# Rebalancing engines in the chunked sequence-block kernel: layernorm apply and the fp16 activation part moved to the Scalar engine, convolutions run in interleaved pairs

A Trainium2 kernel in raw Bass, reviewed for correctness before it was run.

## The reference

~~~python
import numpy as np
import jax
import jax.numpy as jnp
def _softmax(x, axis=-1):
    return jax.nn.softmax(x, axis=axis)
def _gelu(x):
    return jax.nn.gelu(x, approximate=True)
def _silu(x):
    return jax.nn.silu(x)
def _sigmoid(x):
    return jax.nn.sigmoid(x)
def _layernorm(x, axis=-1, eps=1e-05):
    m = jnp.mean(x, axis=axis, keepdims=True)
    v = jnp.var(x, axis=axis, keepdims=True)
    return (x - m) / jnp.sqrt(v + eps)
def _scatter_add(tgt, idx, src, axis=0):
    return tgt.at[idx].add(src)
def _segment_sum(src, seg, n):
    return jax.ops.segment_sum(src, seg, n)
kernel_name = 'mk_seq_postln_d1_jaxref_r2_486bb3'
def setup_inputs(seed: int=0):
    np.random.seed(seed)
    _w = jnp.asarray
    def _L0_attn_setup():
        import jax, jax.numpy as jnp
        import numpy as np
        D_MODEL = 512
        D_STATE = 16
        D_CONV = 4
        EXPAND = 2
        E = EXPAND * D_MODEL
        B, L = (4, 2048)
        key = jax.random.key(seed)
        ks = jax.random.split(key, 8)
        x = jax.random.normal(ks[0], (B, L, D_MODEL), dtype=jnp.float32)
        W_in = jax.random.normal(ks[1], (D_MODEL, 2 * E), dtype=jnp.float32) * 0.02
        b_in = jnp.zeros((2 * E,), dtype=jnp.float32)
        conv_w = jax.random.normal(ks[2], (E, 1, D_CONV), dtype=jnp.float32) * 0.1
        conv_b = jnp.zeros((E,), dtype=jnp.float32)
        A = jax.random.normal(ks[3], (E, D_STATE), dtype=jnp.float32) * 0.01
        C = jax.random.normal(ks[4], (E, D_STATE), dtype=jnp.float32) * 0.01
        Dp = jnp.ones((E,), dtype=jnp.float32) * 0.01
        W_out = jax.random.normal(ks[5], (E, D_MODEL), dtype=jnp.float32) * 0.02
        b_out = jnp.zeros((D_MODEL,), dtype=jnp.float32)
        return {'x': x, 'W_in': W_in, 'b_in': b_in, 'conv_w': conv_w, 'conv_b': conv_b, 'A': A, 'C': C, 'Dp': Dp, 'W_out': W_out, 'b_out': b_out}
    _L0_attn_in = _L0_attn_setup()
    def _L0_ffn_setup():
        import jax, jax.numpy as jnp
        import numpy as np
        B, S, H, F, G = (8, 1024, 512, 2048, 128)
        EPS = 1e-05
        def _dequant(q, scales, g):
            K, N = q.shape
            w = (q.astype(jnp.float32) - 128.0).reshape(K // g, g, N) * scales[:, None, :]
            return w.reshape(K, N)
        key = jax.random.key(seed)
        ks = jax.random.split(key, 8)
        x = jax.random.normal(ks[0], (B, S, H), dtype=jnp.float32)
        ln_gamma = jnp.ones((H,), jnp.float32)
        ln_beta = jnp.zeros((H,), jnp.float32)
        fc1_q = jax.random.randint(ks[1], (H, F), 0, 128, dtype=jnp.int32)
        fc2_q = jax.random.randint(ks[2], (F, H), 0, 128, dtype=jnp.int32)
        fc1_scales = jax.random.uniform(ks[3], (H // G, F), jnp.float32) * 0.02 + 0.001
        fc2_scales = jax.random.uniform(ks[4], (F // G, H), jnp.float32) * 0.02 + 0.001
        fc1_bias = jax.random.normal(ks[5], (F,), jnp.float32) * 0.02
        fc2_bias = jax.random.normal(ks[6], (H,), jnp.float32) * 0.02
        return {'x': x, 'ln_gamma': ln_gamma, 'ln_beta': ln_beta, 'fc1_q': fc1_q, 'fc1_scales': fc1_scales, 'fc1_bias': fc1_bias, 'fc2_q': fc2_q, 'fc2_scales': fc2_scales, 'fc2_bias': fc2_bias}
    _L0_ffn_in = _L0_ffn_setup()
    _d = {'L0_attn_x': _L0_attn_in['x'], 'L0_attn_W_in': _L0_attn_in['W_in'], 'L0_attn_b_in': _L0_attn_in['b_in'], 'L0_attn_conv_w': _L0_attn_in['conv_w'], 'L0_attn_conv_b': _L0_attn_in['conv_b'], 'L0_attn_A': _L0_attn_in['A'], 'L0_attn_C': _L0_attn_in['C'], 'L0_attn_Dp': _L0_attn_in['Dp'], 'L0_attn_W_out': _L0_attn_in['W_out'], 'L0_attn_b_out': _L0_attn_in['b_out'], 'L0_ffn_ln_gamma': _L0_ffn_in['ln_gamma'], 'L0_ffn_ln_beta': _L0_ffn_in['ln_beta'], 'L0_ffn_fc1_q': _L0_ffn_in['fc1_q'], 'L0_ffn_fc1_scales': _L0_ffn_in['fc1_scales'], 'L0_ffn_fc1_bias': _L0_ffn_in['fc1_bias'], 'L0_ffn_fc2_q': _L0_ffn_in['fc2_q'], 'L0_ffn_fc2_scales': _L0_ffn_in['fc2_scales'], 'L0_ffn_fc2_bias': _L0_ffn_in['fc2_bias']}
    _x0 = _d['L0_attn_x']
    _d['L0_attn_x'] = jax.random.normal(jax.random.fold_in(jax.random.key(seed), 1), (8, 1024, 512), dtype=_x0.dtype)
    del _x0
    return _d
def reference(L0_attn_x, L0_attn_W_in, L0_attn_b_in, L0_attn_conv_w, L0_attn_conv_b, L0_attn_A, L0_attn_C, L0_attn_Dp, L0_attn_W_out, L0_attn_b_out, L0_ffn_ln_gamma, L0_ffn_ln_beta, L0_ffn_fc1_q, L0_ffn_fc1_scales, L0_ffn_fc1_bias, L0_ffn_fc2_q, L0_ffn_fc2_scales, L0_ffn_fc2_bias):
    def _L0_attn_ref(x, W_in, b_in, conv_w, conv_b, A, C, Dp, W_out, b_out):
        import jax, jax.numpy as jnp
        import numpy as np
        D_MODEL = 512
        D_STATE = 16
        D_CONV = 4
        EXPAND = 2
        E = EXPAND * D_MODEL
        B, L = (4, 2048)
        Bb, Ll, _ = x.shape
        x_and_z = x @ W_in + b_in
        x_proj, z = jnp.split(x_and_z, 2, axis=-1)
        xc = jnp.transpose(x_proj, (0, 2, 1))
        xc = jax.lax.conv_general_dilated(xc, conv_w, window_strides=(1,), padding=[(D_CONV - 1, 0)], dimension_numbers=('NCH', 'OIH', 'NCH'), feature_group_count=E)
        x_conv = jnp.transpose(xc + conv_b[None, :, None], (0, 2, 1))
        def step(h, xt):
            h = jnp.tanh(xt @ A + h)
            yt = h @ C.T + Dp * xt
            return (h, yt)
        h0 = jnp.zeros((Bb, D_STATE), dtype=x.dtype)
        _, ys = jax.lax.scan(step, h0, jnp.transpose(x_conv, (1, 0, 2)))
        x_s4 = jnp.transpose(ys, (1, 0, 2))
        y = jax.nn.sigmoid(z) * x_s4
        return y @ W_out + b_out
    def _L0_ffn_ref(x, ln_gamma, ln_beta, fc1_q, fc1_scales, fc1_bias, fc2_q, fc2_scales, fc2_bias):
        import jax, jax.numpy as jnp
        import numpy as np
        B, S, H, F, G = (8, 1024, 512, 2048, 128)
        EPS = 1e-05
        def _dequant(q, scales, g):
            K, N = q.shape
            w = (q.astype(jnp.float32) - 128.0).reshape(K // g, g, N) * scales[:, None, :]
            return w.reshape(K, N)
        residual = x
        mu = jnp.mean(x, axis=-1, keepdims=True)
        var = jnp.mean(jnp.square(x - mu), axis=-1, keepdims=True)
        h = (x - mu) * jax.lax.rsqrt(var + EPS) * ln_gamma + ln_beta
        hf = h.reshape(-1, H)
        w1 = _dequant(fc1_q, fc1_scales, G)
        y = hf @ w1 + fc1_bias
        y = jax.nn.silu(y)
        w2 = _dequant(fc2_q, fc2_scales, G)
        z = y @ w2 + fc2_bias
        return residual + 0.5 * z.reshape(residual.shape)
    x = L0_attn_x
    x = _layernorm(x + _L0_attn_ref(x, L0_attn_W_in, L0_attn_b_in, L0_attn_conv_w, L0_attn_conv_b, L0_attn_A, L0_attn_C, L0_attn_Dp, L0_attn_W_out, L0_attn_b_out), axis=-1)
    x = _layernorm(x + _L0_ffn_ref(x, L0_ffn_ln_gamma, L0_ffn_ln_beta, L0_ffn_fc1_q, L0_ffn_fc1_scales, L0_ffn_fc1_bias, L0_ffn_fc2_q, L0_ffn_fc2_scales, L0_ffn_fc2_bias), axis=-1)
    return x
_drawn_inputs = setup_inputs
def setup_inputs(seed=0):
    import zlib
    import numpy as np
    out = dict(_drawn_inputs(seed))
    spreads = {'L0_attn_b_in': (0.0, 0.8),
     'L0_attn_conv_b': (0.0, 0.8),
     'L0_attn_Dp': (0.009999999776482582, 0.6),
     'L0_attn_b_out': (0.0, 0.388),
     'L0_ffn_ln_gamma': (1.0, 0.2),
     'L0_ffn_ln_beta': (0.0, 0.1)}
    factors = {'L0_attn_W_in': 8.0,
     'L0_attn_conv_w': 8.0,
     'L0_attn_A': 8.0,
     'L0_attn_C': 8.0,
     'L0_attn_W_out': 8.0,
     'L0_ffn_fc1_bias': 173.648,
     'L0_ffn_fc2_bias': 200.0}
    for name, (base, spread) in spreads.items():
        noise = np.random.default_rng([zlib.crc32(name.encode()), seed]).standard_normal(out[name].shape)
        drawn = base * np.exp(spread * noise) if base else spread * noise
        out[name] = jnp.asarray(drawn.astype(out[name].dtype))
    for name, factor in factors.items():
        out[name] = (out[name] * factor).astype(out[name].dtype)
    return out
~~~

## The kernel before

This version passed the check below.

Parts that the change does not touch are left out, as marked.

~~~python
from contextlib import ExitStack
import concourse.bass as bass
from concourse import mybir
F32 = mybir.dt.float32
F16 = mybir.dt.float16
I32 = mybir.dt.int32
ALU = mybir.AluOpType
ACT = mybir.ActivationFunctionType
P = 128
B, L, D = 8, 1024, 512
E, NS, KC = 1024, 16, 4
F, G = 2048, 128
T = 64
TOK = B * T
CHUNKS = L // T
TT = TOK // P
KD, KE, KF = D // P, E // P, F // P
PAD = KC - 1
W_SCALE = 64.0
C_SCALE = 16.0
GATE_SCALE = 2.0 * C_SCALE
EPS = 1e-5
COL_BIN = 0
COL_CW = COL_BIN + 2 * KE
COL_CB = COL_CW + KE * KC
COL_DP = COL_CB + KE
COL_GAM = COL_DP + KE
COL_BET = COL_GAM + KD
COL_B1 = COL_BET + KD
COL_S1 = COL_B1 + KF
NPAR = COL_S1 + KF * KD
STEP_U = 5
STEP_SEL = 6
STEP_CHAIN = 6
CHAIN_STEPS = 10
STEP_H = KF
LAG = 2
def chain_range(s):
    per = -(-T // CHAIN_STEPS)
    a = min(T, max(0, s - STEP_CHAIN) * per)
    return a, min(T, a + per) if STEP_CHAIN <= s < STEP_CHAIN + CHAIN_STEPS else a
def seq_block_kernel(nc, xT_d, x_d, win_d, wout_d, q1_d, q2_d, s2_d, par_d, bout_d, b2_d, a_d, ct_d,
                     selu_d, selh_d, ident_d, out_d):
    ctx = ExitStack()
    with ctx:
        def sb(name, shape, dt):
            return ctx.enter_context(nc.sbuf_tensor(name, shape, dt))
        def sem(name):
            return ctx.enter_context(nc.semaphore(name))
# ... lines 50 to 57 left out
        selh = sb("selh", [P, 2, B, 3 * NS], F16)
        ident = sb("ident", [P, P], F32)
        par = sb("par", [P, NPAR], F32)
        bz_half = sb("bz_half", [P, KE], F32)
        dp_sc = sb("dp_sc", [P, KE], F32)
        bout = sb("bout", [P, D], F32)
        b2h = sb("b2h", [P, D], F32)
        neg_half = sb("neg_half", [P, TT], F32)
        xT_raw = sb("xT_raw", [P, KD, TOK], F32)
        xT = sb("xT", [P, 2, KD, TOK], F16)
        xres = sb("xres", [P, TT, D], F32)
        xp = sb("xp", [P, KE, B, PAD + T], F32)
        conv_acc = sb("conv_acc", [P, B, T], F32)
        u_part = sb("u_part", [P, TOK], F32)
        u_sb = sb("u_sb", [P, T], F32)
        h_sb = sb("h_sb", [P, 1 + T], F32)
        h_hi = sb("h_hi", [P, T], F16)
        h_lo = sb("h_lo", [P, T], F16)
        h3 = sb("h3", [3 * NS, TOK], F16)
        x1 = sb("x1", [P, TT, D], F32)
        nrm = sb("nrm", [P, TT, D], F32)
        nT = sb("nT", [P, 2, KD, TOK], F16)
        stats = sb("stats", [P, 3, TT, 6], F32)
        mv = sb("mv", [P, 3, TT, 2], F32)
        veps = sb("veps", [P, 3, TT], F32)
        rstd = sb("rstd", [P, 3, TT], F32)
        fa = sb("fa", [P, 2, TOK], F32)
        ft = sb("ft", [P, 2, TOK], F32)
        fy = sb("fy", [P, 2, TOK], F32)
        ring = sb("ring", [P, 4, 2, TOK], F16)
        bank = [ctx.enter_context(nc.psum_tensor(f"bank{n}", [P, 512], F32)) for n in range(8)]
        acc_bank, work = bank[0:4], bank[4:8]
        s_par = sem("params_loaded")
        s_const = sem("consts_loaded")
        s_stage = [sem(f"stage_loaded{n}") for n in range(2)]
        s_scl = sem("scales_loaded")
        s_wconv = sem("weights_converted")
        s_wconv_hi = sem("weights_hi_part")
        s_w1 = sem("fc1_converted")
# ... lines 97 to 105 left out
        s_xp_ps = sem("xp_psum")
        s_xp = sem("xp_ready")
        s_conv = sem("conv_step")
        s_u_ps = sem("u_part_psum")
        s_upart = sem("u_part_ready")
# ... lines 111 to 120 left out
        s_v = sem("v_ready")
        s_y = sem("y_ready")
        s_yhi = sem("y_hi")
        s_ylo = sem("y_lo")
        s_ok = sem("out_proj_step")
        s_o_ps = sem("out_proj_psum")
        s_xb = sem("x_plus_bias")
        s_r = sem("residual_sum")
        s_st = [sem(f"ln{n}_stats") for n in range(3)]
        s_mv = [sem(f"ln{n}_meanvar") for n in range(3)]
        s_ve = [sem(f"ln{n}_vareps") for n in range(3)]
        s_rs = [sem(f"ln{n}_rstd") for n in range(3)]
        s_x1 = sem("x1_ready")
        s_n = sem("norm_ready")
        s_x1b = sem("x1_plus_bias")
        s_nt_ps = sem("normT_psum")
        s_nt = sem("normT_ready")
        s_nhi = sem("normT_hi")
        s_nlo = sem("normT_lo")
        s_p_ps = sem("fc1_group_psum")
        s_a0 = sem("fc1_group0")
        s_acc = sem("fc1_groups")
        s_silu = sem("silu_ready")
        s_ahi = sem("act_hi")
        s_alo = sem("act_lo")
        s_fk = sem("fc2_step")
        s_z2 = sem("fc2_psum")
        s_r2 = sem("residual2_sum")
        s_on = sem("out_ready")
        s_out = sem("out_stored")
        stage = [x1[:, :, :].rearrange("p a b -> p (a b)"), nrm[:, :, :].rearrange("p a b -> p (a b)")]
        scales = fa[:, :, :].rearrange("p a b -> p (a b)")
        def wait(eng, s, chunk, per, n):
            v = chunk * per + n
            if isinstance(v, int) and v <= 0:
                return
            eng.wait_ge(s, v)
        def col(c):
            return par[:, c:c + 1]
        def heads(ap):
            return ap.rearrange("p (b t) -> p b t", b=B)
        PIECES = [("win_x", 0), ("win_x", 1), ("win_z", 0), ("win_z", 1), ("wout", 0), ("wout", 1)] \
            + [("w1", g) for g in range(KD)] + [("w2", g) for g in range(4)]
        N_EARLY = 6
# ... lines 165 to 174 left out
        def stage_free(eng, n):
# ... lines 176 to 179 left out
            if kind == "w1":
                eng.wait_ge(s_w1, k + 1)
            elif kind == "w2":
                eng.wait_ge(s_deq, 6 * (k + 1))
            else:
                eng.wait_ge(s_wconv, m + 1)
        block = ctx.enter_context(nc.Block())
        @block.sync
        def _(sp):
# ... lines 189 to 192 left out
            def load_piece(n):
                kind, k = PIECES[n]
                stage_free(sp, n)
                dst = stage[n % 2]
                if kind in ("w1", "w2"):
                    dst = dst.bitcast(I32)
                src = stage_src(kind, k)
                if kind != "w1":
                    dst = dst.rearrange("p (a b) -> p a b", a=src.shape[1])
                sp.dma_start(dst, src).then_inc(s_stage[n % 2], 16)
            sp.dma_start(par[:, :], par_d).then_inc(s_par, 16)
            load_piece(0)
            load_xT(0)
            load_piece(1)
            for dst, src in ((a_sb[:, :, :], a_d), (selu[:, :, :], selu_d), (selh[:, :, :, :], selh_d),
                             (ct_raw[:, :], ct_d), (ident[:, :], ident_d), (bout[:, :], bout_d), (b2h[:, :], b2_d)):
                sp.dma_start(dst, src).then_inc(s_const, 16)
            load_x(0)
            for n in range(2, len(PIECES)):
                load_piece(n)
                if PIECES[n][0] == "w2":
                    for half in range(2):
# ... lines 215 to 217 left out
                        sp.dma_start(scales, s2_d[g * D:(g + 2) * D].partition_broadcast(P)).then_inc(s_scl, 16)
            def rnd(c, front, back, more):
                if more:
                    wait(sp, s_xhi, c, 4, 4)
# ... lines 222 to 224 left out
                if back:
                    if front:
                        wait(sp, s_r, c - 1, 4, 4)
                        load_x(c)
                    wait(sp, s_on, c - 1, 4, 4)
                    sp.dma_start(out_d[c - 1], x1[:, :, :]).then_inc(s_out, 16)
            rnd(0, True, False, True)
            with sp.Fori(1, CHUNKS - 1) as c:
# ... lines 233 to 237 left out
        def _(act):
# ... lines 239 to 243 left out
            def xp_evac(c, e):
                wait(act, s_xp_ps, c, 8, e + 1)
                wait(act, s_v, c - 1, 8, e + 1)
                nc.scalar.activation(xp[:, e, :, PAD:PAD + T], heads(work[e % 2][:, :]), ACT.Identity,
                                     bias=col(COL_BIN + e), scale=1.0 / W_SCALE).then_inc(s_xp, 1)
            def nT_evac(c, k):
                wait(act, s_nt_ps, c, 4, k + 1)
                if k >= 2:
                    wait(act, s_nlo, c, 4, k - 1)
                    wait(act, s_nhi, c, 4, k - 1)
                else:
                    wait(act, s_y, c, 8, 7 + k)
                nc.scalar.activation(ft[:, k % 2, :], work[2 + k % 2][:, :], ACT.Identity,
                                     bias=col(COL_BET + k), scale=col(COL_GAM + k)).then_inc(s_nt, 1)
            def fc1_first(c, s):
                wait(act, s_p_ps, c, 4 * KF, 4 * s + 1)
                if s >= 2:
                    wait(act, s_silu, c, KF, s - 1)
                nc.scalar.activation(fa[:, s % 2, :], work[0][:, :], ACT.Identity,
                                     bias=col(COL_B1 + s), scale=col(COL_S1 + KD * s)).then_inc(s_a0, 1)
            def silu(c, s):
                wait(act, s_acc, c, 3 * KF, 3 * s + 3)
                if s >= 2:
                    wait(act, s_alo, c, KF, s - 1)
                    wait(act, s_ahi, c, KF, s - 1)
                else:
                    wait(act, s_ylo, c, 8, 7 + s)
                    wait(act, s_yhi, c, 8, 7 + s)
                nc.scalar.activation(fy[:, s % 2, :], fa[:, s % 2, :], ACT.Silu).then_inc(s_silu, 1)
            def u_part_evac(c):
                wait(act, s_u_ps, c, 1, 1)
# ... lines 275 to 284 left out
            def h_step(c, t):
# ... lines 286 to 288 left out
                nc.scalar.activation(h_sb[:, t + 1:t + 2], h_sb[:, t:t + 1], ACT.Tanh,
                                     bias=u_sb[:, t:t + 1]).then_inc(s_h, 1)
            def h3_evac(c):
                wait(act, s_h_ps, c, 1, 1)
                wait(act, s_c_ps, c - 1, 8, 8)
                nc.scalar.activation(h3[:, :], work[3][0:3 * NS, :], ACT.Copy).then_inc(s_h3, 1)
            def gate_tanh(c, e):
                wait(act, s_z_ps, c, 8, e + 1)
                if e >= 2:
                    wait(act, s_y, c, 8, e - 1)
                else:
                    wait(act, s_nlo, c - 1, 4, 3 + e)
                    wait(act, s_nhi, c - 1, 4, 3 + e)
                nc.scalar.activation(ft[:, e % 2, :], work[e % 2][:, :], ACT.Tanh,
                                     bias=bz_half[:, e:e + 1], scale=0.5 / W_SCALE).then_inc(s_th, 1)
            def rnd(c, front, back, more):
                if front:
                    for e in range(KE):
                        xp_evac(c, e)
                if back:
                    for k in range(KD):
                        nT_evac(c - 1, k)
                for s in range(KF + LAG):
                    if front and s == STEP_U:
                        u_part_evac(c)
                    if front and s == STEP_SEL:
                        carry(c)
                        u_evac(c)
                    if front and s == STEP_H:
                        h3_evac(c)
                    if back and s < KF:
                        fc1_first(c - 1, s)
                    a, z = chain_range(s) if front else (0, 0)
                    half = a + (z - a) // 2
                    for t in range(a, half):
                        h_step(c, t)
                    if back and 1 <= s <= KF:
                        silu(c - 1, s - 1)
                    for t in range(half, z):
                        h_step(c, t)
                if front:
                    for e in range(KE):
                        gate_tanh(c, e)
                if more:
                    for k in range(KD):
                        x_hi(c + 1, k)
            nc.scalar.preload_act_table_set("silu_and_others")
            for k in range(KD):
                x_hi(0, k)
            act.wait_ge(s_par, 16)
            act.wait_ge(s_setup, 4)
            rnd(0, True, False, True)
            with act.Fori(1, CHUNKS - 1) as c:
                rnd(c, True, True, True)
            rnd(CHUNKS - 1, True, True, False)
            rnd(CHUNKS, False, True, False)
        @block.vector
        def _(dve):
# ... lines 347 to 351 left out
            def setup():
                dve.wait_ge(s_par, 16)
                nc.vector.tensor_scalar(bz_half[:, :], par[:, COL_BIN + KE:COL_BIN + 2 * KE], 0.5, None,
                                        ALU.mult).then_inc(s_setup, 1)
                nc.vector.memset(xp[:, :, :, 0:PAD], 0.0).then_inc(s_setup, 1)
                nc.vector.memset(h_sb[:, T:T + 1], 0.0).then_inc(s_setup, 1)
                nc.vector.tensor_scalar(dp_sc[:, :], par[:, COL_DP:COL_DP + KE], C_SCALE, None,
                                        ALU.mult).then_inc(s_setup, 1)
            def setup_ct():
                dve.wait_ge(s_const, 16 * 7)
                ct_link(nc.vector.tensor_scalar(ct3[:, :], ct_raw[:, :], C_SCALE, None, ALU.mult))
                dve.wait_ge(s_ct, 1)
                lo = slice(2 * NS, 3 * NS)
                ct_link(nc.vector.scalar_tensor_tensor(ct3[lo, :], ct_raw[lo, :], C_SCALE, ct3[lo, :],
                                                       ALU.mult, ALU.subtract))
            def split_piece(n):
                kind, k = PIECES[n]
                dve.wait_ge(s_stage[n % 2], 16 * (n // 2 + 1))
                if kind == "wout":
                    hi, lo = (wout[:, q, 4 * k:4 * k + 4, :] for q in range(2))
                    raw = stage[n % 2].rearrange("p (a b) -> p a b", a=4)
                else:
                    at = 0 if kind == "win_x" else E
                    hi, lo = (win[:, q, 2 * k:2 * k + 2, at:at + E] for q in range(2))
                    raw = stage[n % 2].rearrange("p (a b) -> p a b", a=2)
                n_conv[0] += 1
                nc.vector.tensor_scalar(hi, raw, W_SCALE, None, ALU.mult).then_inc(s_wconv_hi, 1)
                dve.wait_ge(s_wconv_hi, n_conv[0])
                nc.vector.scalar_tensor_tensor(lo, raw, W_SCALE, hi, ALU.mult, ALU.subtract)\
                    .then_inc(s_wconv, 1)
            def dequant_piece(n):
# ... lines 383 to 385 left out
                for half in range(2):
                    m = 2 * k + half
                    w = raw[:, half * 2 * D:(half + 1) * 2 * D]
                    dve.wait_ge(s_scl, 16 * (m + 1))
                    nc.vector.scalar_tensor_tensor(w, w.bitcast(I32), -128.0, scales, ALU.add, ALU.mult)\
                        .then_inc(s_deq, 1)
                    dve.wait_ge(s_deq, 3 * m + 1)
                    w = w.rearrange("p (a b) -> p a b", a=2)
                    hi, lo = (w2[:, q, 2 * m:2 * m + 2, :] for q in range(2))
                    nc.vector.tensor_scalar(hi, w, W_SCALE, None, ALU.mult).then_inc(s_deq, 1)
                    dve.wait_ge(s_deq, 3 * m + 2)
                    nc.vector.scalar_tensor_tensor(lo, w, W_SCALE, hi, ALU.mult, ALU.subtract)\
                        .then_inc(s_deq, 1)
            def x_lo(c, k):
                wait(dve, s_xhi, c, 4, k + 1)
                nc.vector.tensor_tensor(xT[:, 1, k, :], xT_raw[:, k, :], xT[:, 0, k, :], ALU.subtract)\
                    .then_inc(s_xlo, 1)
            def conv(c, e):
                x, per = xp[:, e], 5 * KE
                wait(dve, s_xp, c, 8, e + 1)
                wait(dve, s_conv, c, per, 5 * e)
                nc.vector.tensor_scalar(conv_acc[:, :, :], x[:, :, 0:T], col(COL_CW + KC * e), col(COL_CB + e),
                                        ALU.mult, ALU.add).then_inc(s_conv, 1)
                for j in range(1, KC - 1):
                    wait(dve, s_conv, c, per, 5 * e + j)
                    nc.vector.scalar_tensor_tensor(conv_acc[:, :, :], x[:, :, j:j + T], col(COL_CW + KC * e + j),
                                                   conv_acc[:, :, :], ALU.mult, ALU.add).then_inc(s_conv, 1)
                wait(dve, s_conv, c, per, 5 * e + 3)
                nc.vector.tensor_copy(x[:, :, 0:PAD], x[:, :, T:T + PAD]).then_inc(s_conv, 1)
                wait(dve, s_conv, c, per, 5 * e + 4)
                nc.vector.scalar_tensor_tensor(x[:, :, PAD:PAD + T], x[:, :, PAD:PAD + T],
                                               col(COL_CW + KC * e + PAD), conv_acc[:, :, :],
                                               ALU.mult, ALU.add).then_inc(s_conv, 1)
            def ln_stats(c, n, src_sem, t):
                wait(dve, src_sem, c, 4, t + 1)
                nc.vector.bn_stats(stats[:, n, t, :], x1[:, t, :]).then_inc(s_st[n], 1)
            def ln_mv(c, n, t):
                dve.wait_ge(s_setup, 4)
                wait(dve, s_st[n], c, 4, t + 1)
                nc.vector.bn_aggr(mv[:, n, t, :], stats[:, n, t, :]).then_inc(s_mv[n], 1)
            def ln_vareps(c, n):
                wait(dve, s_mv[n], c, 4, 4)
                nc.vector.tensor_scalar(veps[:, n, :], mv[:, n, :, 1], EPS, None, ALU.add).then_inc(s_ve[n], 1)
            def ln_apply(c, n, t, dst, done):
                wait(dve, s_rs[n], c, 1, 1)
                nc.vector.tensor_scalar(dst[:, t, :], x1[:, t, :], mv[:, n, t, 0:1], rstd[:, n, t:t + 1],
                                        ALU.subtract, ALU.mult).then_inc(done, 1)
            def residual(c, t):
                wait(dve, s_o_ps, c, 4, t + 1)
                wait(dve, s_xb, c, 4, t + 1)
                wait(dve, s_out, c - 1, 16, 16)
                nc.vector.scalar_tensor_tensor(x1[:, t, :], acc_bank[t][:, :], 1.0 / (GATE_SCALE * W_SCALE),
                                               xres[:, t, :], ALU.mult, ALU.add).then_inc(s_r, 1)
            def residual2(c, t):
                wait(dve, s_z2, c, 4, t + 1)
                wait(dve, s_x1b, c, 4, t + 1)
                nc.vector.scalar_tensor_tensor(x1[:, t, :], acc_bank[t][:, :], 0.5 / W_SCALE,
                                               x1[:, t, :], ALU.mult, ALU.add).then_inc(s_r2, 1)
            def nT_parts(c, k):
                wait(dve, s_nt, c, 4, k + 1)
# ... lines 446 to 448 left out
                wait(dve, s_nhi, c, 4, k + 1)
                nc.vector.tensor_tensor(nT[:, 1, k, :], ft[:, k % 2, :], nT[:, 0, k, :], ALU.subtract)\
                    .then_inc(s_nlo, 1)
            def fc1_groups(c, s):
                for g in range(1, KD):
                    wait(dve, s_p_ps, c, 4 * KF, 4 * s + g + 1)
                    if g == 1:
                        wait(dve, s_a0, c, KF, s + 1)
                    else:
                        wait(dve, s_acc, c, 3 * KF, 3 * s + g - 1)
                    nc.vector.scalar_tensor_tensor(fa[:, s % 2, :], work[g][:, :], col(COL_S1 + KD * s + g),
                                                   fa[:, s % 2, :], ALU.mult, ALU.add).then_inc(s_acc, 1)
            def act_hi(c, s):
                wait(dve, s_silu, c, KF, s + 1)
                if s >= 4:
                    wait(dve, s_fk, c, KF - 1, s - 3)
                else:
                    if s == 3:
                        wait(dve, s_o_ps, c, 4, 4)
                    else:
                        wait(dve, s_ok, c, KE - 1, 5 + s)
                nc.vector.tensor_copy(ring[:, s % 4, 0, :], fy[:, s % 2, :]).then_inc(s_ahi, 1)
            def h_parts(c):
                wait(dve, s_h, c, T + 1, T + 1)
                wait(dve, s_h_ps, c - 1, 1, 1)
                nc.vector.tensor_copy(h_hi[:, :], h_sb[:, 1:T + 1]).then_inc(s_hhi, 1)
                wait(dve, s_hhi, c, 1, 1)
                nc.vector.tensor_tensor(h_lo[:, :], h_sb[:, 1:T + 1], h_hi[:, :], ALU.subtract).then_inc(s_hlo, 1)
            def gate(c, e):
                wait(dve, s_conv, c, 5 * KE, 5 * (e + 1))
                wait(dve, s_c_ps, c, 8, e + 1)
                if e >= 2:
                    wait(dve, s_ylo, c, 8, e - 1)
                    wait(dve, s_yhi, c, 8, e - 1)
                else:
                    wait(dve, s_alo, c - 1, KF, KF - 1 + e)
                    wait(dve, s_ahi, c - 1, KF, KF - 1 + e)
                y = fy[:, e % 2, :]
                nc.vector.scalar_tensor_tensor(heads(y), xp[:, e, :, PAD:PAD + T], dp_sc[:, e:e + 1],
                                               heads(work[2 + e % 2][:, :]), ALU.mult, ALU.add).then_inc(s_v, 1)
                wait(dve, s_v, c, 8, e + 1)
                wait(dve, s_th, c, 8, e + 1)
                nc.vector.scalar_tensor_tensor(y, ft[:, e % 2, :], 1.0, y, ALU.add, ALU.mult).then_inc(s_y, 1)
                wait(dve, s_y, c, 8, e + 1)
                if e >= 4:
                    wait(dve, s_ok, c, KE - 1, e - 3)
                elif e == 3:
                    wait(dve, s_z2, c - 1, 4, 4)
                else:
                    wait(dve, s_fk, c - 1, KF - 1, KF - 3 + e)
                nc.vector.tensor_copy(ring[:, e % 4, 0, :], y).then_inc(s_yhi, 1)
            def rnd(c, front, back, more):
                j = c - 1
                if back:
                    for t in range(TT):
                        residual(j, t)
                    for t in range(TT):
                        ln_stats(j, 0, s_r, t)
                    for t in range(TT):
                        ln_mv(j, 0, t)
                    ln_vareps(j, 0)
                if front:
                    conv(c, 0)
                if back:
                    for t in range(TT):
                        ln_apply(j, 0, t, x1, s_x1)
                    for t in range(TT):
                        ln_stats(j, 1, s_x1, t)
                    for t in range(TT):
                        ln_mv(j, 1, t)
                    ln_vareps(j, 1)
                if front:
                    conv(c, 1)
                if back:
                    for t in range(TT):
                        ln_apply(j, 1, t, nrm, s_n)
                if front:
                    conv(c, 2)
                    conv(c, 3)
                if back:
                    for k in range(KD):
                        nT_parts(j, k)
                for s in range(KF + LAG):
                    if back and s < KF:
                        fc1_groups(j, s)
                    if front and s == STEP_H:
                        h_parts(c)
                    if back and 1 <= s <= KF:
                        act_hi(j, s - 1)
                    if front and s < 4:
                        conv(c, 4 + s)
                if not back:
                    for n in range(len(PIECES)):
                        if PIECES[n][0] == "w2":
                            dequant_piece(n)
                if back:
                    for t in range(TT):
                        residual2(j, t)
                    for t in range(TT):
                        ln_stats(j, 2, s_r2, t)
                    for t in range(TT):
                        ln_mv(j, 2, t)
                    ln_vareps(j, 2)
                if front:
                    for e in range(KE):
                        if back and e == 1:
                            for t in range(TT):
                                ln_apply(j, 2, t, x1, s_on)
                        gate(c, e)
                elif back:
                    for t in range(TT):
                        ln_apply(j, 2, t, x1, s_on)
                if more:
                    for k in (0, 2):
                        x_lo(c + 1, k)
            setup()
            for n in range(2):
                split_piece(n)
            for k in (0, 2):
                x_lo(0, k)
            for n in range(2, N_EARLY):
                split_piece(n)
            setup_ct()
            rnd(0, True, False, True)
# ... lines 573 to 577 left out
        def _(pool):
            def x_lo(c, k):
                wait(pool, s_xhi, c, 4, k + 1)
                nc.gpsimd.tensor_tensor(xT[:, 1, k, :], xT_raw[:, k, :], xT[:, 0, k, :], ALU.subtract)\
                    .then_inc(s_xlo2, 1)
            def x_bias(c, t):
                if t == 0:
                    wait(pool, s_xres_in, c, 16, 16)
                nc.gpsimd.tensor_tensor(xres[:, t, :], xres[:, t, :], bout[:, :], ALU.add).then_inc(s_xb, 1)
            def ln_rstd(c, n):
                wait(pool, s_ve[n], c, 1, 1)
                nc.gpsimd.tensor_tensor(rstd[:, n, :], veps[:, n, :], neg_half[:, :], ALU.pow)\
                    .then_inc(s_rs[n], 1)
            def x1_bias(c, t):
                wait(pool, s_n, c, 4, t + 1)
                nc.gpsimd.tensor_tensor(x1[:, t, :], x1[:, t, :], b2h[:, :], ALU.add).then_inc(s_x1b, 1)
            def act_lo(c, s):
                wait(pool, s_ahi, c, KF, s + 1)
                nc.gpsimd.tensor_tensor(ring[:, s % 4, 1, :], fy[:, s % 2, :], ring[:, s % 4, 0, :],
                                        ALU.subtract).then_inc(s_alo, 1)
            def y_lo(c, e):
                wait(pool, s_yhi, c, 8, e + 1)
                nc.gpsimd.tensor_tensor(ring[:, e % 4, 1, :], fy[:, e % 2, :], ring[:, e % 4, 0, :],
                                        ALU.subtract).then_inc(s_ylo, 1)
            def rnd(c, front, back, more):
                j = c - 1
                if back:
                    ln_rstd(j, 0)
                    ln_rstd(j, 1)
                if not back:
                    for t in range(TT):
                        x_bias(c, t)
                    for n in range(len(PIECES)):
                        kind, g = PIECES[n]
                        if kind == "w1":
                            pool.wait_ge(s_stage[n % 2], 16 * (n // 2 + 1))
                            nc.gpsimd.tensor_scalar(q1[:, g, :], stage[n % 2].bitcast(I32), -128.0, 1.0,
                                                    ALU.add, ALU.mult).then_inc(s_w1, 1)
                for s in range(1, KF + 1):
                    if back:
                        act_lo(j, s - 1)
                        if s <= TT:
                            x1_bias(j, s - 1)
                        if front and TT < s <= 2 * TT:
                            x_bias(c, s - 1 - TT)
                if back:
                    ln_rstd(j, 2)
                if front:
                    for e in range(KE):
                        y_lo(c, e)
# ... lines 628 to 633 left out
            pool.wait_ge(s_const, 16 * 7)
            nc.gpsimd.tensor_scalar(b2h[:, :], b2h[:, :], 0.5, 0.0, ALU.mult, ALU.add).then_inc(s_pool0, 1)
            pool.wait_ge(s_pool0, 2)
            rnd(0, True, False, True)
# ... lines 638 to 642 left out
        def _(pe):
# ... lines 644 to 653 left out
            def x_proj(c, e):
# ... lines 655 to 658 left out
                if e < 2:
                    wait(pe, s_th, c - 1, 8, 7 + e)
                else:
                    wait(pe, s_xp, c, 8, e - 1)
                in_proj(work[e % 2][:, :], e).then_inc(s_xp_ps, 1)
            def norm_T(c, k):
                if k == 0:
                    wait(pe, s_n, c, 4, 4)
                if k < 2:
                    wait(pe, s_v, c, 8, 7 + k)
                else:
                    wait(pe, s_nt, c, 4, k - 1)
                for t in range(TT):
                    mm = nc.tensor.transpose(work[2 + k % 2][:, t * P:(t + 1) * P], nrm[:, t, k * P:(k + 1) * P],
                                             ident[:, :])
                mm.then_inc(s_nt_ps, 1)
            def fc1(c, s, front):
                for g in range(KD):
                    if s == 0:
                        wait(pe, s_nhi, c, 4, g + 1)
                        wait(pe, s_nlo, c, 4, g + 1)
                        if g < 2:
                            if front:
                                wait(pe, s_xp, c + 1, 8, 7 + g)
                            else:
                                wait(pe, s_th, c, 8, 7 + g)
                        else:
                            wait(pe, s_nt, c, 4, g + 1)
                    elif g == 0:
                        wait(pe, s_a0, c, KF, s)
                    else:
                        wait(pe, s_acc, c, 3 * KF, 3 * (s - 1) + g)
                    if front and g == 3 and s == STEP_U:
                        wait(pe, s_upart, c + 1, 1, 1)
                    if front and g == 3 and s == STEP_SEL:
                        wait(pe, s_u, c + 1, 1, 1)
                    w = q1[:, g, s * P:(s + 1) * P]
                    nc.tensor.matmul(work[g][:, :], w, nT[:, 0, g, :], start=True, stop=False)
                    nc.tensor.matmul(work[g][:, :], w, nT[:, 1, g, :], start=False, stop=True).then_inc(s_p_ps, 1)
            def fc2(c, s):
                if s == 0:
                    wait(pe, s_r, c, 4, 4)
                wait(pe, s_ahi, c, KF, s + 1)
                wait(pe, s_alo, c, KF, s + 1)
                for t in range(TT):
                    tok = slice(t * P, (t + 1) * P)
                    mm = three(acc_bank[t][:, :], ring[:, s % 4, 0, tok], ring[:, s % 4, 1, tok],
                               w2[:, 0, s, :], w2[:, 1, s, :], s == 0, s == KF - 1)
                    if s == KF - 1:
                        mm.then_inc(s_z2, 1)
                if s < KF - 1:
                    mm.then_inc(s_fk, 1)
            def u_proj(c, back):
                wait(pe, s_conv, c, 5 * KE, 5 * KE)
                if back:
                    wait(pe, s_acc, c - 1, 3 * KF, 3 * STEP_U)
                for e in range(KE):
                    q = 32 * (e % 4)
                    mm = nc.tensor.matmul(work[3][q:q + 32, :], a_sb[:, e, :], xp[:, e, :, PAD:PAD + T],
                                          start=e < 4, stop=e >= 4, tile_position=(0, q))
                mm.then_inc(s_u_ps, 1)
            def u_select(c, back):
                wait(pe, s_upart, c, 1, 1)
                if back:
                    wait(pe, s_acc, c - 1, 3 * KF, 3 * STEP_SEL)
                for b in range(B):
                    mm = nc.tensor.matmul(work[3][:, 0:T], selu[:, b, :], u_part[:, b * T:(b + 1) * T],
                                          start=b == 0, stop=b == B - 1)
                mm.then_inc(s_U_ps, 1)
            def h_select(c, back):
                wait(pe, s_hlo, c, 1, 1)
                wait(pe, s_hhi, c, 1, 1)
                if back:
                    wait(pe, s_acc, c - 1, 3 * KF, 3 * KF)
                for b in range(B):
                    o = work[3][0:3 * NS, b * T:(b + 1) * T]
# ... lines 735 to 739 left out
            def z_proj(c, e, back):
                if e >= 2:
                    wait(pe, s_th, c, 8, e - 1)
                elif back:
                    if e == 0:
                        wait(pe, s_a0, c - 1, KF, KF)
                    else:
                        wait(pe, s_acc, c - 1, 3 * KF, 3 * KF - 2)
                else:
                    wait(pe, s_xp, c, 8, 7 + e)
                in_proj(work[e % 2][:, :], KE + e).then_inc(s_z_ps, 1)
            def ch_proj(c, e, back):
                if e == 0:
                    wait(pe, s_h3, c, 1, 1)
                if e >= 2:
                    wait(pe, s_v, c, 8, e - 1)
                elif e == 0 and back:
                    wait(pe, s_acc, c - 1, 3 * KF, 3 * KF - 1)
                nc.tensor.matmul(work[2 + e % 2][:, :], ct3[:, e * P:(e + 1) * P], h3[:, :],
                                 start=True, stop=True).then_inc(s_c_ps, 1)
            def out_proj(c, k, back):
                if k == 0 and back:
                    wait(pe, s_r2, c - 1, 4, 4)
                wait(pe, s_yhi, c, 8, k + 1)
                wait(pe, s_ylo, c, 8, k + 1)
                for t in range(TT):
                    tok = slice(t * P, (t + 1) * P)
                    mm = three(acc_bank[t][:, :], ring[:, k % 4, 0, tok], ring[:, k % 4, 1, tok],
                               wout[:, 0, k, :], wout[:, 1, k, :], k == 0, k == KE - 1)
                    if k == KE - 1:
                        mm.then_inc(s_o_ps, 1)
                if k < KE - 1:
                    mm.then_inc(s_ok, 1)
            def rnd(c, front, back, more):
                if front:
                    for e in range(KE):
# ... lines 776 to 818 left out
def kernel(**inputs):
# ... lines 820 to 829 left out
    A = v["L0_attn_A"]
# ... lines 831 to 861 left out
    for name, a in arrays.items():
        a = np.ascontiguousarray(a)
        feed[f"{name}_dram"] = a
        args.append(nc.dram_tensor(f"{name}_dram", a.shape, mybir.dt.from_np(a.dtype), kind="ExternalInput").ap())
    args.append(nc.dram_tensor("out_dram", (CHUNKS, P, TT, D), F32, kind="ExternalOutput").ap())
# ... lines 867 to 871 left out
~~~

## The change

The change takes work off the Vector engine. The normalise step of all three layernorms becomes one Scalar `Identity` activation with per-partition `scale=rstd` and `bias=-mean*rstd`, where the bias comes from a tiny Vector op, `ln_shift`. The fp16 high part of the SiLU output is now a second `Silu` activation written straight into `ring`. The depthwise convolution handles two channel blocks at a time with two accumulators, so that each step's semaphore wait is covered by the other block's step.

~~~diff
--- before.py
+++ after.py
@@ -66,9 +66,9 @@
         xT_raw = sb("xT_raw", [P, KD, TOK], F32)
         xT = sb("xT", [P, 2, KD, TOK], F16)
         xres = sb("xres", [P, TT, D], F32)
         xp = sb("xp", [P, KE, B, PAD + T], F32)
-        conv_acc = sb("conv_acc", [P, B, T], F32)
+        conv_acc = sb("conv_acc", [P, 2, B, T], F32)
         u_part = sb("u_part", [P, TOK], F32)
         u_sb = sb("u_sb", [P, T], F32)
         h_sb = sb("h_sb", [P, 1 + T], F32)
         h_hi = sb("h_hi", [P, T], F16)
@@ -80,8 +80,9 @@
         stats = sb("stats", [P, 3, TT, 6], F32)
         mv = sb("mv", [P, 3, TT, 2], F32)
         veps = sb("veps", [P, 3, TT], F32)
         rstd = sb("rstd", [P, 3, TT], F32)
+        nmr = sb("nmr", [P, 3, TT], F32)
         fa = sb("fa", [P, 2, TOK], F32)
         ft = sb("ft", [P, 2, TOK], F32)
         fy = sb("fy", [P, 2, TOK], F32)
         ring = sb("ring", [P, 4, 2, TOK], F16)
@@ -129,8 +130,9 @@
         s_st = [sem(f"ln{n}_stats") for n in range(3)]
         s_mv = [sem(f"ln{n}_meanvar") for n in range(3)]
         s_ve = [sem(f"ln{n}_vareps") for n in range(3)]
         s_rs = [sem(f"ln{n}_rstd") for n in range(3)]
+        s_nm = [sem(f"ln{n}_shift") for n in range(3)]
         s_x1 = sem("x1_ready")
         s_n = sem("norm_ready")
         s_x1b = sem("x1_plus_bias")
         s_nt_ps = sem("normT_psum")
@@ -254,12 +256,26 @@
                 else:
                     wait(act, s_y, c, 8, 7 + k)
                 nc.scalar.activation(ft[:, k % 2, :], work[2 + k % 2][:, :], ACT.Identity,
                                      bias=col(COL_BET + k), scale=col(COL_GAM + k)).then_inc(s_nt, 1)
+            def ln_apply(c, n, t, dst, done):
+                wait(act, s_nm[n], c, 1, 1)
+                nc.scalar.activation(dst[:, t, :], x1[:, t, :], ACT.Identity, bias=nmr[:, n, t:t + 1],
+                                     scale=rstd[:, n, t:t + 1]).then_inc(done, 1)
+            def act_hi(c, s):
+                wait(act, s_acc, c, 3 * KF, 3 * s + 3)
+                if s >= 4:
+                    wait(act, s_fk, c, KF - 1, s - 3)
+                elif s == 3:
+                    wait(act, s_o_ps, c, 4, 4)
+                else:
+                    wait(act, s_ok, c, KE - 1, 5 + s)
+                nc.scalar.activation(ring[:, s % 4, 0, :], fa[:, s % 2, :], ACT.Silu).then_inc(s_ahi, 1)
             def fc1_first(c, s):
                 wait(act, s_p_ps, c, 4 * KF, 4 * s + 1)
                 if s >= 2:
                     wait(act, s_silu, c, KF, s - 1)
+                    wait(act, s_ahi, c, KF, s - 1)
                 nc.scalar.activation(fa[:, s % 2, :], work[0][:, :], ACT.Identity,
                                      bias=col(COL_B1 + s), scale=col(COL_S1 + KD * s)).then_inc(s_a0, 1)
             def silu(c, s):
                 wait(act, s_acc, c, 3 * KF, 3 * s + 3)
@@ -301,11 +317,17 @@
                     wait(act, s_nhi, c - 1, 4, 3 + e)
                 nc.scalar.activation(ft[:, e % 2, :], work[e % 2][:, :], ACT.Tanh,
                                      bias=bz_half[:, e:e + 1], scale=0.5 / W_SCALE).then_inc(s_th, 1)
             def rnd(c, front, back, more):
-                if front:
-                    for e in range(KE):
+                for e in range(KE):
+                    if front:
                         xp_evac(c, e)
+                    if back and e == 1:
+                        for t in range(TT):
+                            ln_apply(c - 1, 0, t, x1, s_x1)
+                    if back and e == 5:
+                        for t in range(TT):
+                            ln_apply(c - 1, 1, t, nrm, s_n)
                 if back:
                     for k in range(KD):
                         nT_evac(c - 1, k)
                 for s in range(KF + LAG):
@@ -323,13 +345,17 @@
                     for t in range(a, half):
                         h_step(c, t)
                     if back and 1 <= s <= KF:
                         silu(c - 1, s - 1)
+                        act_hi(c - 1, s - 1)
                     for t in range(half, z):
                         h_step(c, t)
-                if front:
-                    for e in range(KE):
+                for e in range(KE):
+                    if front:
                         gate_tanh(c, e)
+                    if back and e == 1:
+                        for t in range(TT):
+                            ln_apply(c - 1, 2, t, x1, s_on)
                 if more:
                     for k in range(KD):
                         x_hi(c + 1, k)
             nc.scalar.preload_act_table_set("silu_and_others")
@@ -399,24 +425,30 @@
             def x_lo(c, k):
                 wait(dve, s_xhi, c, 4, k + 1)
                 nc.vector.tensor_tensor(xT[:, 1, k, :], xT_raw[:, k, :], xT[:, 0, k, :], ALU.subtract)\
                     .then_inc(s_xlo, 1)
-            def conv(c, e):
-                x, per = xp[:, e], 5 * KE
-                wait(dve, s_xp, c, 8, e + 1)
-                wait(dve, s_conv, c, per, 5 * e)
-                nc.vector.tensor_scalar(conv_acc[:, :, :], x[:, :, 0:T], col(COL_CW + KC * e), col(COL_CB + e),
-                                        ALU.mult, ALU.add).then_inc(s_conv, 1)
-                for j in range(1, KC - 1):
-                    wait(dve, s_conv, c, per, 5 * e + j)
-                    nc.vector.scalar_tensor_tensor(conv_acc[:, :, :], x[:, :, j:j + T], col(COL_CW + KC * e + j),
-                                                   conv_acc[:, :, :], ALU.mult, ALU.add).then_inc(s_conv, 1)
-                wait(dve, s_conv, c, per, 5 * e + 3)
-                nc.vector.tensor_copy(x[:, :, 0:PAD], x[:, :, T:T + PAD]).then_inc(s_conv, 1)
-                wait(dve, s_conv, c, per, 5 * e + 4)
-                nc.vector.scalar_tensor_tensor(x[:, :, PAD:PAD + T], x[:, :, PAD:PAD + T],
-                                               col(COL_CW + KC * e + PAD), conv_acc[:, :, :],
-                                               ALU.mult, ALU.add).then_inc(s_conv, 1)
+            def conv(c, pair):
+                per, at = 5 * KE, 10 * pair
+                for j in range(5):
+                    for i in range(2):
+                        e = 2 * pair + i
+                        x, acc = xp[:, e], conv_acc[:, i]
+                        if j == 0:
+                            wait(dve, s_xp, c, 8, e + 1)
+                            wait(dve, s_conv, c, per, at - 1 + i)
+                            nc.vector.tensor_scalar(acc, x[:, :, 0:T], col(COL_CW + KC * e), col(COL_CB + e),
+                                                    ALU.mult, ALU.add).then_inc(s_conv, 1)
+                            continue
+                        wait(dve, s_conv, c, per, at + 2 * j - 1 + i)
+                        if j < KC - 1:
+                            nc.vector.scalar_tensor_tensor(acc, x[:, :, j:j + T], col(COL_CW + KC * e + j), acc,
+                                                           ALU.mult, ALU.add).then_inc(s_conv, 1)
+                        elif j == KC - 1:
+                            nc.vector.tensor_copy(x[:, :, 0:PAD], x[:, :, T:T + PAD]).then_inc(s_conv, 1)
+                        else:
+                            nc.vector.scalar_tensor_tensor(x[:, :, PAD:PAD + T], x[:, :, PAD:PAD + T],
+                                                           col(COL_CW + KC * e + PAD), acc,
+                                                           ALU.mult, ALU.add).then_inc(s_conv, 1)
             def ln_stats(c, n, src_sem, t):
                 wait(dve, src_sem, c, 4, t + 1)
                 nc.vector.bn_stats(stats[:, n, t, :], x1[:, t, :]).then_inc(s_st[n], 1)
             def ln_mv(c, n, t):
@@ -425,12 +457,12 @@
                 nc.vector.bn_aggr(mv[:, n, t, :], stats[:, n, t, :]).then_inc(s_mv[n], 1)
             def ln_vareps(c, n):
                 wait(dve, s_mv[n], c, 4, 4)
                 nc.vector.tensor_scalar(veps[:, n, :], mv[:, n, :, 1], EPS, None, ALU.add).then_inc(s_ve[n], 1)
-            def ln_apply(c, n, t, dst, done):
+            def ln_shift(c, n):
                 wait(dve, s_rs[n], c, 1, 1)
-                nc.vector.tensor_scalar(dst[:, t, :], x1[:, t, :], mv[:, n, t, 0:1], rstd[:, n, t:t + 1],
-                                        ALU.subtract, ALU.mult).then_inc(done, 1)
+                nc.vector.scalar_tensor_tensor(nmr[:, n, :], mv[:, n, :, 0], -1.0, rstd[:, n, :],
+                                               ALU.mult, ALU.mult).then_inc(s_nm[n], 1)
             def residual(c, t):
                 wait(dve, s_o_ps, c, 4, t + 1)
                 wait(dve, s_xb, c, 4, t + 1)
                 wait(dve, s_out, c - 1, 16, 16)
@@ -457,26 +489,16 @@
                     else:
                         wait(dve, s_acc, c, 3 * KF, 3 * s + g - 1)
                     nc.vector.scalar_tensor_tensor(fa[:, s % 2, :], work[g][:, :], col(COL_S1 + KD * s + g),
                                                    fa[:, s % 2, :], ALU.mult, ALU.add).then_inc(s_acc, 1)
-            def act_hi(c, s):
-                wait(dve, s_silu, c, KF, s + 1)
-                if s >= 4:
-                    wait(dve, s_fk, c, KF - 1, s - 3)
-                else:
-                    if s == 3:
-                        wait(dve, s_o_ps, c, 4, 4)
-                    else:
-                        wait(dve, s_ok, c, KE - 1, 5 + s)
-                nc.vector.tensor_copy(ring[:, s % 4, 0, :], fy[:, s % 2, :]).then_inc(s_ahi, 1)
             def h_parts(c):
                 wait(dve, s_h, c, T + 1, T + 1)
                 wait(dve, s_h_ps, c - 1, 1, 1)
                 nc.vector.tensor_copy(h_hi[:, :], h_sb[:, 1:T + 1]).then_inc(s_hhi, 1)
                 wait(dve, s_hhi, c, 1, 1)
                 nc.vector.tensor_tensor(h_lo[:, :], h_sb[:, 1:T + 1], h_hi[:, :], ALU.subtract).then_inc(s_hlo, 1)
             def gate(c, e):
-                wait(dve, s_conv, c, 5 * KE, 5 * (e + 1))
+                wait(dve, s_conv, c, 5 * KE, 10 * (e // 2) + 9 + e % 2)
                 wait(dve, s_c_ps, c, 8, e + 1)
                 if e >= 2:
                     wait(dve, s_ylo, c, 8, e - 1)
                     wait(dve, s_yhi, c, 8, e - 1)
@@ -501,64 +523,49 @@
                 j = c - 1
                 if back:
                     for t in range(TT):
                         residual(j, t)
-                    for t in range(TT):
                         ln_stats(j, 0, s_r, t)
                     for t in range(TT):
                         ln_mv(j, 0, t)
                     ln_vareps(j, 0)
+                    ln_shift(j, 0)
                 if front:
                     conv(c, 0)
                 if back:
-                    for t in range(TT):
-                        ln_apply(j, 0, t, x1, s_x1)
                     for t in range(TT):
                         ln_stats(j, 1, s_x1, t)
                     for t in range(TT):
                         ln_mv(j, 1, t)
                     ln_vareps(j, 1)
+                    ln_shift(j, 1)
                 if front:
                     conv(c, 1)
-                if back:
-                    for t in range(TT):
-                        ln_apply(j, 1, t, nrm, s_n)
-                if front:
-                    conv(c, 2)
-                    conv(c, 3)
                 if back:
                     for k in range(KD):
                         nT_parts(j, k)
                 for s in range(KF + LAG):
                     if back and s < KF:
                         fc1_groups(j, s)
                     if front and s == STEP_H:
                         h_parts(c)
-                    if back and 1 <= s <= KF:
-                        act_hi(j, s - 1)
-                    if front and s < 4:
-                        conv(c, 4 + s)
+                    if front and s in (0, 2):
+                        conv(c, 2 + s // 2)
                 if not back:
                     for n in range(len(PIECES)):
                         if PIECES[n][0] == "w2":
                             dequant_piece(n)
                 if back:
                     for t in range(TT):
                         residual2(j, t)
-                    for t in range(TT):
                         ln_stats(j, 2, s_r2, t)
                     for t in range(TT):
                         ln_mv(j, 2, t)
                     ln_vareps(j, 2)
+                    ln_shift(j, 2)
                 if front:
                     for e in range(KE):
-                        if back and e == 1:
-                            for t in range(TT):
-                                ln_apply(j, 2, t, x1, s_on)
                         gate(c, e)
-                elif back:
-                    for t in range(TT):
-                        ln_apply(j, 2, t, x1, s_on)
                 if more:
                     for k in (0, 2):
                         x_lo(c + 1, k)
             setup()
~~~

## The check

The check is the build for the chip, then a run in the instruction-level simulator with its race detector on. The run must end, and the outputs must be finite and agree with the reference within bounds. The ways it can end:

A. it passes
B. a data race: two accesses to the same memory (SBUF, PSUM or DRAM) that nothing orders, a PSUM bank conflict among them
C. a semaphore race: a wait that different increments can meet, or an increment or clear that is not ordered with a wait and can change what the wait sees
D. deadlock or hang: instructions wait on each other for ever, whether the build finds the cycle, the simulator stops, or the run times out
E. NaN or inf turns up in an output or on the way
F. wrong values: finite, but they differ from the reference by more than the check allows
G. a read of memory that was never written or still holds another tile's data, or an access out of bounds
H. the build refuses the kernel: no space, an operand or instruction that the hardware rules do not allow, or a check of the builder such as low-precision accumulation
I. the chip stops the program with an error

## The review, before the run

**Activation high part (`fa`, `fy`, `ring`, `s_ahi`).**
- `s_ahi` now has one producer, ACT. `fc1_first` at s rewrites `fa[:, s % 2]` after waiting for `s_silu` and `s_ahi` at s-1, so both readers from s-2 are done. Both were issued one loop iteration earlier, so ACT does not wait on itself.
- Ring reuse keeps its guards. For s >= 4, `s_fk` at s-3 means `fc2(s-4)` is finished. For s < 3, `s_ok` at 5+s means `out_proj(4+s)` is finished. For s = 3 the guard is `s_o_ps` at 4.
- Pool's `act_lo` inherits the ring guard through `s_ahi`.
- This is the least trusted place. `act_lo` reads `fy`, which `silu` writes, but waits only on `s_ahi`. Formerly DVE's `act_hi` waited on `s_silu`; now only ACT program order puts `silu(s)` before `act_hi(s)`. ScalarE is a strict FIFO, so the later increment implies that the earlier instruction completed.
- The old kernel already relied on in-order completion. PE increments once after many matmuls, and `ln_mv(t)` waits for `s_st` at t+1 with later `bn_stats` in flight.

**Layernorm on ACT (`x1`, `nrm`, `nmr`, `rstd`).**
- `ln_shift` waits on `s_rs[n]`, which follows `s_ve` and `s_mv`. `ln_apply` waits on `s_nm[n]`, so the statistics reads of `x1` precede the in-place write.
- `s_x1`, `s_n` and `s_on` still count four per chunk.
- `nmr` and `rstd` are rewritten a chunk later. For n=0 DVE has passed `s_x1`. For n=1 it has passed `s_nt`, which follows `s_n`. For n=2 `residual` has passed `s_out`, which follows `s_on`.
- `nrm` is also staging buffer 1. ACT's first write follows DVE's round-0 dequantisation through `s_nm[1]`, and Pool's fc1 reads through `s_w1` and the reload.
- Pool's `x1_bias` waits on `s_n`, so ACT has already read that `x1` slice.

**Convolution counts.**
- Op (j, i) of a pair is increment `10*pair + 2j + i + 1`. The wait `at + 2*j - 1 + i` names op (j-1, i) exactly.
- At j = 0 the waits `at-1` and `at` cover the last reader of accumulators 0 and 1. For pair 0 of chunk 0 they are -1 and 0, which the helper skips.
- The halo copy follows the last tap that reads the halo. The final tap follows the copy.
- The gate's `10 * (e // 2) + 9 + e % 2` is the final tap of channel block e. The total is still 40, as `u_proj` expects.
- All four pairs run in rounds with and without a back half: 0 and 1 before the loop, 2 and 3 at s = 0 and s = 2.

**Deadlock.**
- ACT does `xp_evac` 0 and 1, then apply 0. DVE does `ln_shift(j, 0)`, then pair 0, which needs only those two evacuations.
- DVE's shift 1 needs apply 0 and Pool. Pair 1 needs evacuations 2 and 3, which ACT issues before apply 1 at e == 5. PE's `x_proj` 7 needs only six evacuations.
- `act_hi(s)` sits in ACT iteration s+1, while the `fc2(s-4)` it needs sits, by `LAG`, around PE iteration s-2.
- Apply 2 needs `ln_shift(j, 2)`, which DVE issues before any gate. It does not depend on `gate_tanh` 2.
- `silu(15)` already stood after `h3_evac`, so moving `act_hi(15)` there adds no cycle.

**Space and rules.** SBUF grows by 2,048 B for `conv_acc` and 48 B for `nmr`. Summing the visible tensors and inferring the omitted ones gives about 211.7 kB per partition, against about 208 KiB usable by the Trainium skill's SBUF page. That is tight but fits. No new PSUM access appears, and every activation function used was in use before.

**Numerics.** `x*rstd - mean*rstd` in fp32 equals the old form up to rounding. Writing `Silu` to fp16 equals rounding `fy`, so hi plus lo still reconstructs it.

Chances: A 83%, B 7%, C 1%, D 3%, E 0.5%, F 1.5%, G 0.5%, H 3%, I 0.5%.

Forecast: A

## The result

The version passed the check.

## Which parts matter

Each of these was run through the same check:

- the change without its part at lines 461 to 505 (from `def act_hi(c, s):`) of the kernel before: passed the check

## Why

The full change passed. So did the change with its part at lines 461 to 505 left out. By line count that part holds the removal of the Vector `act_hi` definition, the gate's new wait, and the merge of the first `residual` and `ln_stats` loops. The call of the Vector `act_hi` lies further down, so the left-out run does not test the move of that work to the Scalar engine.

**Gate wait.** The old `5 * (e + 1)` gives 5 for `e = 0`. In the interleaved order, increment 5 is tap `j = 2` of block 0, while its final tap is increment 9. For odd `e`, both forms give the same number. The old form still passed, so the new number, though accurate, is not the only thing that protects the gate.

One cover is the next line, `wait(dve, s_c_ps, c, 8, e + 1)`. `ch_proj` follows `s_h3`, and the state behind that comes from `u_proj`, which waits for all 40 with `wait(pe, s_conv, c, 5 * KE, 5 * KE)`. Some links of this chain are in omitted lines.

**Convolution taps.** For `j` of 1 or more, step (j, i) waits for `at + 2*j - 1 + i`, which is the increment of the same block's previous step. One less would let a tap read an accumulator still being written. Two more would make the step wait for its own increment, a deadlock. Neither slip was run.

**Layernorm apply on the Scalar engine.** `ln_shift` follows `s_rs[n]`, which follows the statistics. `wait(act, s_nm[n], c, 1, 1)` therefore orders the in-place write of `x1` after its readers on the Vector engine.

`nrm` is read by the transposes of the previous chunk. The Scalar engine passed those when `nT_evac` waited for all four `s_nt_ps` counts.

The calls sit under `if back and e == 1` and `e == 5`, outside `if front`. Inside `if front`, the last round would never apply, and `ln_stats(j, 1, s_x1, t)` would wait for ever (not run).

**`fa`, `fy` and `ring`.** Two Scalar readers now use `fa`, and `fc1_first` waits for both `s_silu` and `s_ahi`. Pool's `act_lo` reads `fy` but waits only for `s_ahi`. What covers it is program order: `silu(c - 1, s - 1)` stands directly before `act_hi(c - 1, s - 1)`. With the two calls swapped, `s_ahi` would no longer show that `fy` was written (not run).

The `ring` guards kept their numbers: `s_fk` at `s - 3`, `s_o_ps` at 4, and `s_ok` at `5 + s`.

**Values.** `act_lo` stores `fy` minus the fp16 part actually written, so the low part takes up, to within its own fp16 rounding, whatever rounding the direct fp16 write makes. The shift form `x*rstd - mean*rstd` subtracts two products. The pass shows it is accurate enough on the checked inputs only; how large the mean may grow against the spread was not measured.

**Not settled.** The convolution pairing, the layernorm move and the activation move were not run separately. Whether the rebalancing saves time was not shown.

## On a chip

The pass leaves open whether `silu`'s write to `fy` has landed on a chip when the later `act_hi` raises `s_ahi`, because that ordering rests on the Scalar engine finishing in order. The Trainium skill's PSUM page calls that queue strict FIFO and says an engine instruction's increment fires on its completion. No run on a chip is shown.

## The review in hindsight

The forecast was right. The deciding step was on the place it trusted least: "now only ACT program order puts `silu(s)` before `act_hi(s)`". It closed this with the Scalar queue's strict FIFO order, and by noting that the earlier kernel, which passed, already let one later increment stand for earlier work on the same engine. The deadlock walk was also sound: it placed the moved work in code order and noted which evacuations come before the first two applies.

Two points were left unsaid; neither makes a step of the review wrong. The review recorded "The gate's `10 * (e // 2) + 9 + e % 2` is the final tap of channel block e" and stopped there. The left-out run shows the number can be too small for even `e` without failing this check. The line below it in `gate`, the wait on `s_c_ps`, pointed to this before any run, since that count comes after `u_proj`'s wait for 40.

For `nrm`, the review closed the staging use in the first round but did not name the transposes of the previous chunk as readers. The Scalar engine's own `nT_evac` waits close that case. Neither point changed the verdict.

## What to carry to other kernels

When work moves to another engine, list again every reader of each buffer it writes, across chunks too, and find which wait on the new engine covers it. When steps are interleaved, renumber every wait that counted them. A pass does not show that each count is right: the run with the old gate count passed because another wait orders the same access. When a count names too early a step, look for what else orders the access, and correct the count all the same.
